# A change to a kernel

A Trainium2 kernel in raw Bass. Each change is traced through the code before it is run; then its result is given, and at the end why.

## The inputs

From the reference program:

~~~python
kernel_name = 'mk_cond_seq_d2_seqx_r4_622d43'
~~~

The reference program's inputs, by name, type and shape:

~~~text
x: float32 [8, 256, 512]
itok_B_17_1546: int32 [8]
itok_B_1_2: int32 [8]
_lenS: int32 [8]
L0_cond_Wq: float32 [512, 512]
L0_cond_Wk: float32 [512, 512]
L0_cond_Wv: float32 [512, 512]
L0_cond_Wp: float32 [512, 512]
L0_cond_bp: float32 [512]
L0_cond_cW1: float32 [512, 2048]
L0_cond_cb1: float32 [2048]
L0_cond_cW2: float32 [2048, 512]
L0_cond_cb2: float32 [512]
L0_cond_mW1: float32 [1024, 2048]
L0_cond_mb1: float32 [2048]
L0_cond_mW2: float32 [2048, 512]
L0_cond_mb2: float32 [512]
L1_cond_W_down: float32 [3, 512, 256]
L1_cond_b_down: float32 [3, 256]
L1_cond_W_up: float32 [3, 256, 512]
L1_cond_b_up: float32 [3, 512]
L1_cond_ln_w: float32 [3, 512]
L1_cond_ln_b: float32 [3, 512]
~~~

## The kernel

This version passes the check below. Parts that the changes do not touch are left out, as marked.

~~~python
from contextlib import ExitStack
import concourse.bass as bass
from concourse import mybir
F32 = mybir.dt.float32
F32R = mybir.dt.float32r
I32 = mybir.dt.int32
ACT = mybir.ActivationFunctionType
ALU = mybir.AluOpType
AX_X = mybir.AxisListType.X
P = 128
LN_EPS = 1e-5
KB = 1024
def build(nc, x, codes, experts, Wq, Wk, Wv, Wp, bp, cW1, cb1, cW2, cb2, mW1, mb1, mW2, mb2,
          W_down, b_down, W_up, b_up, ln_w, ln_b, out):
    B, T, V = x.shape
    H = cW1.shape[1]
    E, _, BN = W_down.shape
    SEQ = 2
    TB = SEQ * T
    NB = B // SEQ
    NBAT = NB // 2
    KT = V // P
    TT = TB // P
    TS = T // P
    MT = BN // P
# ... lines 26 to 31 left out
    out_rows = out.rearrange("b t v -> (b t) v")
# ... lines 33 to 49 left out
    for _, n in BIAS:
# ... lines 51 to 54 left out
    with ExitStack() as ctx:
        sb = lambda name, shape, dt=F32: ctx.enter_context(nc.sbuf_tensor(name, shape, dt))
        sem = lambda name: ctx.enter_context(nc.semaphore(name))
        arena = sb("arena", [P, 220 * 256])
# ... lines 59 to 61 left out
        ident = sb("ident", [P, P])
        bias = sb("bias", [P, NROW])
        bd_all = sb("bd_all", [P, B * MT])
        bu_all = sb("bu_all", [P, B * KT])
        BD, BU, NCOL = NROW, NROW + B * MT, NROW + B * (MT + KT)
        codes_i = sb("codes_i", [P, B], I32)
        codes_f = sb("codes_f", [P, B])
        feat_i = sb("feat_i", [P, KT], I32)
        feat_f = sb("feat_f", [P, KT])
        cb_all = sb("cb_all", [P, NB, KT, SEQ])
        exp_i = sb("exp_i", [1, B], I32)
        exp_n = sb("exp_n", [1, B])
        exp_f = sb("exp_f", [1, B])
        exp_id = sb("exp_id", [1, B], I32)
        mx = sb("mx", [P, TT])
        nmx = sb("nmx", [P, TT])
        rsum = sb("rsum", [P, TT])
        rinv = sb("rinv", [P, TT])
        stat = sb("stat", [P, TT, 6])
        mv = sb("mv", [P, TT, 2])
# ... lines 82 to 88 stand in the diff
        ta_hi = at("ta_hi", X0, [P, 7, 2, TB], F32R)
        ta_lo = at("ta_lo", X0 + 28 * KB, [P, 7, 2, TB], F32R)
        tc_hi = at("tc_hi", Y0, [P, 7, 2, TB], F32R)
        tc_lo = at("tc_lo", Y0 + 28 * KB, [P, 7, 2, TB], F32R)
        hid_hi = [at(f"hid_hi{i}", o, [P, 2, 2, 2, TB], F32R) for i, o in enumerate((Y0, X0))]
        hid_lo = [at(f"hid_lo{i}", o + 16 * KB, [P, 2, 2, 2, TB], F32R) for i, o in enumerate((Y0, X0))]
        w2_hi = [at(f"w2_hi{i}", o + 32 * KB, [P, 2, 2, V], F32R) for i, o in enumerate((Y0, X0))]
        w2_lo = [at(f"w2_lo{i}", o + 40 * KB, [P, 2, 2, V], F32R) for i, o in enumerate((Y0, X0))]
        w1_hi = [at(f"w1_hi{i}", W1H + o * KB, [P, 7, 2, P], F32R) for i, o in enumerate((18, 0))]
        w1_lo = [at(f"w1_lo{i}", W1H + (o + 7) * KB, [P, 7, 2, P], F32R) for i, o in enumerate((18, 0))]
# ... lines 99 to 101 left out
        w2_raw = at("w2_raw", W2R, [P, 2, 2, V])
        sbc = at("sbc", SB0, [P, 3, 4, TB])
        acc = at("acc", ACC0, [P, KT, 2 * TB])
        xf = at("xf", R0, [P, 2, KT, TB])
        x_blk = [at(f"x_blk{i}", o, [P, KT * TB]) for i, o in enumerate((W2R, X0 + 48 * KB))]
        x_hi = at("x_hi", X0, [P, 2, KT, TB], F32R)
        x_lo = at("x_lo", X0 + 16 * KB, [P, 2, KT, TB], F32R)
        y_hi = [at(f"y_hi{i}", o, [P, KT, TB], F32R) for i, o in enumerate((X0 + 32 * KB, Y0 + 32 * KB))]
        y_lo = [at(f"y_lo{i}", o, [P, KT, TB], F32R) for i, o in enumerate((X0 + 40 * KB, Y0 + 40 * KB))]
        probs = at("probs", X0 + 48 * KB, [P, 2, TT, T])
        aw_hi = [at(f"aw_hi{i}", Y0 + o * KB, [P, KT * V], F32R) for i, o in enumerate((0, 16))]
        aw_lo = [at(f"aw_lo{i}", Y0 + o * KB, [P, KT * V], F32R) for i, o in enumerate((8, 24))]
        pT_hi = [at(f"pT_hi{i}", o, [P, SEQ, TS * T], F32R) for i, o in enumerate((Y0 + 48 * KB, SB0))]
# ... lines 115 to 118 left out
        sjunk = at("sjunk", X0 + 24 * KB, [P, 5, 2, V])
# ... lines 120 to 138 left out
        ln_p = [at(f"ln_p{k}", o, [P, SEQ, 2, V]) for k, o in enumerate((W2R, Y0, Y0 + 48 * KB, X0))]
        z_last = at("z_last", R0, [P, SEQ, TT, V])
        def z_tile(n, t):
            if n >= 2 * NBAT - 2:
                return z_last[:, n % 2, t, :]
            return acc[:, t, n % 2 * TB:(n % 2 + 1) * TB]
        ps = [ctx.enter_context(nc.psum_tensor(f"bank{i}", [P, 512], F32)) for i in range(8)]
        wq_in, wk_in, wv_in = ([sem(f"w{w}_in{t}") for t in range(KT)] for w in "qkv")
        wp_in, bias_in, codes_in, experts_in, bd_in = (sem(n) for n in (
            "wp_in", "bias_in", "codes_in", "experts_in", "bd_in"))
        proj_out, xd_out, xr_in = sem("proj_out"), sem("xd_out"), sem("xr_in")
        x_in = [sem(f"x_in{i}") for i in range(2)]
        aw_in = [sem(f"aw_in{s}") for s in range(3)]
        bu_in, xf_done, xb_done = sem("bu_in"), sem("xf_done"), sem("xb_done")
        w1_in = [sem(f"w1_in{s}") for s in range(2)]
        w2_in = [sem(f"w2_in{s}") for s in range(2)]
        e_in = [[sem(f"e_in{t}_{s}") for s in range(2)] for t in range(3)]
        pre_in = [sem(f"pre_in{s}") for s in range(3)]
        pre_out = [sem(f"pre_out{s}") for s in range(3)]
        ln_in = [sem(f"ln_in{s}") for s in range(2)]
        stored = [sem(f"stored{s}") for s in range(2)]
        wtr_mm, fold_mm, bias_mm, v_mm, s_mm, pT_mm, down_mm, up_mm, l2_mm = (sem(n) for n in (
            "wtr_mm", "fold_mm", "bias_mm", "v_mm", "s_mm", "pT_mm", "down_mm", "up_mm",
            "l2_mm"))
        y_mm, pv_mm, x_h, ao_done = ([sem(f"{n}{k}") for k in range(KT)] for n in ("y_mm", "pv_mm", "x_h", "ao_done"))
        z_done = [sem(f"z_done{p}") for p in range(2)]
        p1_mm, p2_mm, p3_mm, p4_mm, p5_mm, p6_mm, p7_mm = (sem(f"p{i}_mm") for i in range(1, 8))
        wtr_hi, wp_h, fold_hi, y_h, v_h, pT_h, exp_done, w1_h1, w1_h2, w2_h, e_h, xp_h, h3_h, t_hi = (
            sem(n) for n in ("wtr_hi", "wp_h", "fold_hi", "y_h", "v_h", "pT_h", "exp_done", "w1_h1",
                             "w1_h2", "w2_h", "e_h", "xp_h", "h3_h", "t_hi"))
        wtr_lo, wp_l, fold_lo, x_l, y_l, v_l, pT_l, w1_l1, w1_l2, w2_l, e_l, xp_l, h3_l, t_lo = (
            sem(n) for n in ("wtr_lo", "wp_l", "fold_lo", "x_l", "y_l", "v_l", "pT_l", "w1_l1", "w1_l2", "w2_l",
                             "e_l", "xp_l", "h3_l", "t_lo"))
        s1_done, s2_done, s5_done, c11_done, c12_done, c22_done, c21_done = (sem(n) for n in (
            "s1_done", "s2_done", "s5_done", "c11_done", "c12_done", "c22_done", "c21_done"))
        g_done = {k: sem(f"g{k}_done") for k in ("11", "12", "22", "21")}
        hid_h = {k: sem(f"hid_h{k}") for k in ("11", "12", "22", "21")}
        hid_l = {k: sem(f"hid_l{k}") for k in ("11", "12", "22", "21")}
        s_step, t_step, evac, resid_done, clip_done = (sem(n) for n in (
            "s_step", "t_step", "evac", "resid_done", "clip_done"))
        consts, iotas, ident_ready, bias_ready, ids_step, ids_ready, cb_step = (sem(n) for n in (
# ... lines 180 to 186 stand in the diff
        chunk_of = lambda i: (i + NQ - 3) % NQ if i >= 2 * NQ else i % NQ
        quad = lambda b, i: QB * b + i
        has_l2 = lambda i: 0 <= i < QB and phase_of(i) != 1
        l2_of = lambda b, i: RB * b + (i if i < NQ else i - NQ)
        T_ORDER = ("B11", "B21", "T1", "B22", "T2", "T3", "T4")
        T_NO = {n: k for k, n in enumerate(T_ORDER)}
        W_NO = {n: k for k, n in enumerate(("A11", "A12", "S1", "S2", "A22", "S3", "S4"))}
        BANKS = ((4, 5, 3), (0, 1, 2))
        Y_BANK, S_BANK, V_BANK = (4, 4, 4, 0), (0, 0, 0, 4), (4, 4, 0, 4)
        E_STAGE = ((0, 0, 0, 0, 0, 0, 0, 0), (0, 0, 1, 1, 2, 2, 0, 0))
# ... lines 197 to 202 stand in the diff
            return nc.tensor.matmul(dst, w_h, a_l, start=False, stop=stop, **kw)
        raws = ((wq_raw, wq_in), (wk_raw, wk_in), (wv_raw, wv_in))
        T_SEQ = ((0, 0), (1, 0), (0, 1), (1, 1), (0, 2), (1, 2), (0, 3), (1, 3), (2, 0), (2, 1), (2, 2), (2, 3))
        def load_weight_tile(queue, i, d):
            dst, landed = raws[i]
            cols = slice(d * P, (d + 1) * P)
            queue.dma_start(dst[:, :, cols], square[i][:, :, cols]).then_inc(landed[d], 16)
        def pe_prologue(pe):
            pe.wait_ge(ident_ready, 1)
            for _ in range(8):
                nc.tensor.transpose(ps[7][:, 0:P], ident[:, :], ident[:, :])
            def weight_tile(c):
# ... lines 215 to 219 left out
                for k in range(KT):
                    last = nc.tensor.transpose(ps[4 + c % 4][:, k * P:(k + 1) * P], src[:, k, d * P:(d + 1) * P],
                                               ident[:, :])
                last.then_inc(wtr_mm, 1)
            def fold_scores(d):
                pe.wait_ge(wtr_lo, 2 * d + 2)
                for m in range(KT):
                    last = mm3(ps[m][:, :], wt_hi[0][:, d, m * P:(m + 1) * P], wt_lo[0][:, d, m * P:(m + 1) * P],
                               wt_hi[1][:, d, :], wt_lo[1][:, d, :], d == 0, d == KT - 1)
                    if d == KT - 1:
                        last.then_inc(fold_mm, 1)
            def fold_values(m):
                for k in range(KT):
# ... lines 233 to 235 left out
                    last = mm3(ps[4 + m][:, :], wt_hi[2][:, k, m * P:(m + 1) * P], wt_lo[2][:, k, m * P:(m + 1) * P],
                               wp_hi[:, k, :], wp_lo[:, k, :], k == 0, k == KT - 1)
                last.then_inc(fold_mm, 1)
# ... lines 239 to 252 left out
        def pe_bias(pe):
# ... lines 254 to 256 left out
            nc.tensor.transpose(ps[3][:, 0:NCOL], bias_rows[0:NCOL, :], ident[0:NCOL, 0:NCOL]).then_inc(bias_mm, 1)
        def pe_y(pe, n):
# ... lines 259 to 267 left out
            for k, tiles in steps:
# ... lines 269 to 273 left out
                for j in tiles:
# ... lines 275 to 283 left out
                    last = mm3(ps[Y_BANK[n] + j][:, :], aw_hi[0][:, w], aw_lo[0][:, w], x_hi[:, i, k, :],
                               x_lo[:, i, k, :], k == 0, k == KT - 1)
                    if k == KT - 1:
                        last.then_inc(y_mm[j], 1)
        def pe_scores(pe, n):
            i = n % 2
            pe.wait_ge(y_l, 4 * n + 4)
            for t in range(TT):
# ... lines 292 to 296 left out
                elif n == 2:
                    pe.wait_ge(y_l, 12 + (2, 3, 0, 1).index(t) + 1)
                elif t < 2:
                    pe.wait_ge(h3_l, 2 + t + 1)
                else:
                    pe.wait_ge(z_cent, t + 1)
                seq = slice(t // TS * T, (t // TS + 1) * T)
                for k in range(KT):
                    last = mm3(ps[S_BANK[n] + t][:, 0:T], y_hi[i][:, k, t * P:(t + 1) * P],
                               y_lo[i][:, k, t * P:(t + 1) * P], x_hi[:, i, k, seq], x_lo[:, i, k, seq],
                               k == 0, k == KT - 1)
                last.then_inc(s_mm, 1)
        def pe_values(pe, n):
# ... lines 310 to 315 left out
            for t in range(TT):
# ... lines 317 to 325 left out
                for k in range(KT):
                    last = mm3(ps[V_BANK[n] + t][:, :], x_hi[:, i, k, t * P:(t + 1) * P],
                               x_lo[:, i, k, t * P:(t + 1) * P], aw_hi[1][:, k * V:(k + 1) * V],
                               aw_lo[1][:, k * V:(k + 1) * V], k == 0, k == KT - 1)
                last.then_inc(v_mm, 1)
        def pe_probs_T(pe, n):
            i = n % 2
            for b in range(SEQ):
                if n < 2:
                    pe.wait_ge(exp_done, 4 + 2 * i + b + 1)
                else:
                    pe.wait_ge(z_cent, 4 + 2 * i + b + 1)
                pe.wait_ge(probs_done, TT * n + (b + 1) * TS)
                for u in range(TS):
                    for s in range(TS):
                        last = nc.tensor.transpose(ps[2 * i + b][:, u * T + s * P:u * T + (s + 1) * P],
                                                   probs[:, i, b * TS + s, u * P:(u + 1) * P], ident[:, :])
                last.then_inc(pT_mm, 1)
        def pe_attend(pe, n):
            i = n % 2
            bank0 = 0 if i else 4
            for b in range(SEQ):
                pe.wait_ge(pT_l, 2 * n + b + 1)
                for e in range(KT):
# ... lines 350 to 353 left out
                    for u in range(TS):
                        w = b * TS + u
                        last = mm3(ps[bank0 + e][:, b * T:(b + 1) * T], vv_hi[i][:, w, e * P:(e + 1) * P],
                                   vv_lo[i][:, w, e * P:(e + 1) * P], pT_hi[i][:, b, u * T:(u + 1) * T],
                                   pT_lo[i][:, b, u * T:(u + 1) * T], u == 0, u == TS - 1)
                    if b == SEQ - 1:
                        last.then_inc(pv_mm[e], 1)
# ... lines 361 to 378 left out
        def pe_down(pe, n, parts=(0, 1)):
            bb, pp = divmod(n, 2)
            b0 = (0, 4, 0, 2)[n]
            (d_hi, d_lo), (p_hi, p_lo) = e_dn[n], xp[n]
            by_part = [(m, s) for m in parts for s in range(SEQ)]
            for m, s in sorted(by_part, key=lambda a: a[1]) if n == 2 * NBAT - 1 else by_part:
                if s == 0:
                    if n == 0:
                        pe.wait_ge((c21_done, c11_done)[m], QB)
                    elif n == 1:
                        pe.wait_ge(z_cent, m + 1)
# ... lines 390 to 394 left out
                for k in range(KT):
                    if m == 0:
                        pe.wait_ge(xp_l, 4 * n + k + 1)
                    w = slice(k * BN + m * P, k * BN + (m + 1) * P)
                    last = mm3(ps[b0 + m][:, s * T:(s + 1) * T], d_hi[:, s, w], d_lo[:, s, w],
                               p_hi[:, k, s * T:(s + 1) * T], p_lo[:, k, s * T:(s + 1) * T],
                               k == 0, k == KT - 1)
                if s == SEQ - 1:
                    last.then_inc(down_mm, 1)
        def pe_up(pe, n):
            bb, pp = divmod(n, 2)
            b0 = 0 if pp else 4
            (u_hi, u_lo), (t_hi3, t_lo3) = e_up[n], h3[n]
            def token_tile(t):
                if n == 0:
                    pe.wait_ge(y_l, 8 + t + 1)
                elif n == 1:
                    pe.wait_ge(v_l, 8 + t + 1)
                elif n == 2:
                    if t < 2:
                        pe.wait_ge((c21_done, c11_done)[t], QB * NBAT - 1)
                    else:
                        pe.wait_ge(evac, 8 * RB * NBAT)
# ... lines 418 to 438 stand in the diff
                    up_tile(t)
        def pe_mlp(pe, b):
            def l1(i, bank, w, t, start):
                hi, lo = (tc_hi, tc_lo) if phase_of(i) == 2 else (ta_hi, ta_lo)
# ... lines 443 to 445 left out
                for k in range(2):
                    last = mm3(ps[BANKS[i % 2][bank]][:, :], w1_hi[i % 2][:, W_NO[w], k, :],
                               w1_lo[i % 2][:, W_NO[w], k, :], hi[:, T_NO[t], k, :], lo[:, T_NO[t], k, :],
                               start and k == 0, k == 1, skip_group_check=True)
                return last
            def first(i, which):
# ... lines 452 to 459 left out
                elif which == 2:
# ... lines 461 to 489 left out
            def l2(i, k):
# ... lines 491 to 504 left out
                for c in range(2):
                    w = slice(j * P, (j + 1) * P)
                    last = mm3(ps[6 + k % 2][:, :], w2_hi[reg][:, slot, c, w], w2_lo[reg][:, slot, c, w],
                               hid_hi[reg][:, slot, c, t, :], hid_lo[reg][:, slot, c, t, :], c == 0, c == 1)
                last.then_inc(l2_mm, 1)
# ... lines 510 to 539 left out
        def act_w1_first(act, b, i, part):
            g = quad(b, i)
            sf = s_g if i == 1 else s_f
            a11, a12, _, _ = raw_blocks(i)
# ... lines 544 to 580 left out
        def act_s(act, b, i, which):
            g = quad(b, i)
            landed, bank, tile, key, done = {1: (p1_mm, 0, 0, "11", s1_done), 2: (p6_mm, 0, 1, "12", s2_done),
# ... lines 584 to 586 left out
            act_copy(sbc[:, i % 3, tile, :], ps[BANKS[i % 2][bank]][:, :]).then_inc(done, 1)
        def act_evac(act, b, k):
            r = l2_of(b, 0)
            t, j = divmod(k, KT)
            bank = ps[6 + k % 2]
# ... lines 592 to 602 left out
        def act_gelu(act, b, i, key):
            g, r = quad(b, i), l2_of(b, i)
            c, t, tile = TILE[key]
            col = (MB1 if phase_of(i) else CB1) + 2 * chunk_of(i) + c
            kw = dict(bias=bias[:, col:col + 1])
            dst = sbc[:, i % 3, tile, :]
            if key == "21" and phase_of(i) == 0:
                act_slot_free(act, b, i, key)
                act.wait_ge(p4_mm, g + 1)
                last = nc.scalar.activation(dst, ps[BANKS[i % 2][0]][:, :], ACT.Gelu, **kw)
                last.then_inc(c21_done, 1)
# ... lines 614 to 617 left out
        def act_hid(act, b, i, key):
# ... lines 619 to 627 left out
            elif b:
                act.wait_ge(z_done[1], 4 * b)
# ... lines 630 to 635 left out
        def t_source(which, name):
            if which == 0:
                return ao[:, int(name[2]) - 1, 2 * (int(name[1]) - 1):2 * int(name[1]), :]
            tok = int(name[2]) - 1
# ... lines 640 to 662 left out
        def act_tiles(act, landed, n0, bank0, dst, done, tiles=range(4)):
# ... lines 664 to 670 left out
        def act_exps(act, n):
            i = n % 2
            for t in range(TT):
                act.wait_ge(nmax_done, TT * n + t + 1)
                nc.scalar.activation(probs[:, i, t, :], ps[S_BANK[n] + t][:, 0:T], ACT.Exp, bias=nmx[:, t:t + 1], scale=SCALE,
                                     accum_out=rsum[:, t:t + 1]).then_inc(exp_done, 1)
# ... lines 677 to 681 left out
        def act_ao(act, n):
            if n == 2:
                for p in range(2):
                    act.wait_ge(stored[p], 64)
# ... lines 686 to 689 left out
        def act_expert_piece(act, bb, k):
            pp, part, s = k // 4, k // 2 % 2, k % 2
# ... lines 692 to 700 left out
            elif n == 1:
                if part:
                    act.wait_ge(up_mm, 4)
# ... lines 704 to 717 left out
        def act_xp(act, n):
            bb, pp = divmod(n, 2)
            for j in range(KT):
# ... lines 721 to 727 left out
                act_copy(xp[n][0][:, j, :], acc[:, j, pp * TB:(pp + 1) * TB]).then_inc(xp_h, 1)
        def act_up_bias(act, n):
            bb, pp = divmod(n, 2)
            for j in range(KT):
                act.wait_ge(xp_l, 4 * n + j + 1)
                for s in range(SEQ):
                    c0 = (2 * n + s) * KT + j
                    part = acc[:, j, pp * TB + s * T:pp * TB + (s + 1) * T]
                    last = nc.scalar.activation(part, part, ACT.Identity, bias=bu_all[:, c0:c0 + 1])
                last.then_inc(xb_done, 1)
        def act_down(act, n, parts=(0, 1)):
            bb, pp = divmod(n, 2)
            bank0 = (0, 4, 0, 2)[n]
            for m in parts:
# ... lines 742 to 752 left out
                for s in range(SEQ):
                    c0 = (2 * n + s) * MT + m
                    cols = slice(s * T, (s + 1) * T)
                    bank = ps[bank0 + m]
                    nc.scalar.activation(h3[n][0][:, m, cols], bank[:, cols], ACT.Gelu, bias=bd_all[:, c0:c0 + 1])
                    last = nc.scalar.activation(gel[n][:, m, cols], bank[:, cols], ACT.Gelu,
                                                bias=bd_all[:, c0:c0 + 1])
                last.then_inc(h3_h, 1)
# ... lines 761 to 899 left out
        def act_expert_last(act):
# ... lines 901 to 906 left out
            act_down(act, 2 * bb)
            for k in (6, 7):
                act_expert_piece(act, bb, k)
            act_down(act, 2 * bb + 1)
# ... lines 911 to 935 stand in the diff
                dve.wait_ge(y_h, 4 * n + c + 1)
                sub(y_lo[n % 2][:, j, :], ps[Y_BANK[n] + j][:, :], y_hi[n % 2][:, j, :]).then_inc(y_l, 1)
        def dve_tiles(dve, hi_sem, n0, bank0, hi, lo, lo_sem, tiles=range(4)):
            for k in tiles:
                dve.wait_ge(hi_sem, n0 + k + 1)
                sub(lo(k), ps[bank0 + k][:, :], hi(k)).then_inc(lo_sem, 1)
        def dve_s(dve, b, i):
# ... lines 943 to 949 left out
            nc.vector.tensor_tensor(sf[:, 0, :, :], a21, a22, ALU.add).then_inc(s_step, 1)
            nc.vector.tensor_tensor(sf[:, 2, :, :], a11, a21, ALU.subtract).then_inc(s_step, 1)
            dve.wait_ge(s_step, 4 * g + 1)
            nc.vector.tensor_tensor(sf[:, 1, :, :], sf[:, 0, :, :], a11, ALU.subtract).then_inc(s_step, 1)
            dve.wait_ge(s_step, 4 * g + 3)
            nc.vector.tensor_tensor(sf[:, 3, :, :], a12, sf[:, 1, :, :], ALU.subtract).then_inc(s_step, 1)
        def dve_w1_first(dve, b, i, parts=(0, 1, 2)):
            g = quad(b, i)
            a11, a12, _, _ = raw_blocks(i)
# ... lines 959 to 976 left out
        def dve_s_pre(dve, b, i, which):
            g = quad(b, i)
            landed, bank, tile, done = {1: (p1_mm, 0, 0, s1_done), 2: (p6_mm, 0, 1, s2_done),
# ... lines 980 to 986 left out
            nc.vector.tensor_tensor(dst, ps[BANKS[i % 2][bank]][:, :], dst, ALU.add).then_inc(done, 1)
        in_count = lambda b, i: sum(1 for q in range(2 * NQ + 3, QB) if q % 3 == i % 3) * b + sum(
            1 for q in range(2 * NQ + 3, i + 1) if q % 3 == i % 3)
        def dve_c21_pre(dve, b, i):
# ... lines 991 to 994 left out
            nc.vector.tensor_tensor(dst, ps[BANKS[i % 2][0]][:, :], dst, ALU.add).then_inc(c21_done, 1)
        def dve_c(dve, b, i, key):
            g = quad(b, i)
            first, landed, bank, tile, done = {"11": (s1_done, p2_mm, 1, 0, c11_done),
# ... lines 999 to 1003 left out
            nc.vector.tensor_tensor(dst, ps[BANKS[i % 2][bank]][:, :], dst, ALU.add).then_inc(done, 1)
# ... lines 1005 to 1011 left out
        def dve_evac(dve, b, i, k):
            r = l2_of(b, i)
            t, j = divmod(k, KT)
            bank = ps[6 + k % 2]
# ... lines 1016 to 1022 left out
            if r % RB == RB - 1:
                nc.vector.scalar_tensor_tensor(out=dst, in0=bank[:, :], scalar=bias[:, MB2 + j:MB2 + j + 1], in1=dst,
                                               op0=ALU.add, op1=ALU.add).then_inc(evac, 1)
            else:
                nc.vector.tensor_tensor(dst, bank[:, :], dst, ALU.add).then_inc(evac, 1)
# ... lines 1028 to 1055 left out
        def dve_resid(dve, b, t):
# ... lines 1057 to 1064 left out
            nc.vector.tensor_tensor(dst, dst, xf[:, t, :, :], ALU.add).then_inc(resid_done, 1)
        def dve_clip(dve, n, tiles=range(4)):
# ... lines 1067 to 1071 left out
        def dve_x_lo(dve, n, tiles=range(4)):
# ... lines 1073 to 1075 left out
        def dve_x_blocks(dve, n, k):
# ... lines 1077 to 1080 left out
            nc.vector.transpose(xf[:, n % 2, k, :], src[:, k * TB:(k + 1) * TB]).then_inc(xf_done, 1)
# ... lines 1082 to 1105 left out
        def dve_expert_piece(dve, bb, k):
            pp, part, s = k // 4, k // 2 % 2, k % 2
# ... lines 1108 to 1110 left out
        def dve_xp(dve, n, tiles=range(4)):
            pp = n % 2
            for j in tiles:
                dve.wait_ge(xp_h, 4 * n + j + 1)
                sub(xp[n][1][:, j, :], acc[:, j, pp * TB:(pp + 1) * TB], xp[n][0][:, j, :]).then_inc(xp_l, 1)
# ... lines 1116 to 1119 left out
        def dve_norm(dve, n, halves=(0, 1)):
            bb, pp = divmod(n, 2)
            bank0 = 0 if pp else 4
            if n:
                dve.wait_ge(z_done[(n - 1) % 2], 4 * ((n - 1) // 2) + 4)
            dve.wait_ge(ln_in[pp], 64 * (bb + 1))
            for h in halves:
                tiles = (2 * h, 2 * h + 1)
                for t in tiles:
                    dve.wait_ge(up_mm, 4 * n + t + 1)
                    nc.vector.bn_stats(stat[:, t, :], ps[bank0 + t][:, :]).then_inc(st_done, 1)
                for t in tiles:
                    dve.wait_ge(st_done, 4 * n + t + 1)
                    nc.vector.bn_aggr(mv[:, t, :], stat[:, t, :]).then_inc(ag_done, 1)
                dve.wait_ge(ag_done, 4 * n + 2 * h + 2)
                nc.vector.tensor_scalar_add(veps[:, 2 * h:2 * h + 2],
                                            mv[:, 2 * h:2 * h + 2, 1:2].rearrange("p t o -> p (t o)"), LN_EPS)\
                    .then_inc(ve_done, 1)
                for t in tiles:
                    nc.vector.scalar_tensor_tensor(out=z_tile(n, t), in0=ps[bank0 + t][:, :], scalar=mv[:, t, 0:1],
                                                   in1=ln_p[n][:, t // TS, 0, :], op0=ALU.subtract, op1=ALU.mult)\
                        .then_inc(z_cent, 1)
                dve.wait_ge(rstd_done, 2 * n + h + 1)
                for t in tiles:
                    dve.wait_ge(z_cent, 4 * n + t + 1)
# ... lines 1145 to 1200 stand in the diff
            nc.vector.tensor_scalar(exp_n[:, :], exp_i[:, :], 0.0, float(E), ALU.is_lt, ALU.mult).then_inc(ids_step, 1)
            dve.wait_ge(ids_step, 1)
            nc.vector.tensor_tensor(exp_f[:, :], exp_n[:, :], exp_i[:, :], ALU.add).then_inc(ids_step, 1)
            dve.wait_ge(ids_step, 2)
            nc.vector.tensor_scalar(exp_id[:, :], exp_f[:, :], 0.0, float(E - 1), ALU.max, ALU.min)\
                .then_inc(ids_ready, 1)
            dve.wait_ge(ident_ready, 1)
            for c, (i, d) in enumerate(T_SEQ):
# ... lines 1209 to 1213 left out
            cols = lambda k: slice(k * V, (k + 1) * V)
            dve_tiles(dve, fold_hi, 0, 0, lambda k: aw_hi[0][:, cols(k)], lambda k: aw_lo[0][:, cols(k)], fold_lo)
            values = lambda tiles: dve_tiles(dve, fold_hi, KT, 4, lambda k: aw_hi[1][:, cols(k)],
                                             lambda k: aw_lo[1][:, cols(k)], fold_lo, tiles)
# ... lines 1218 to 1492 left out
        def pool_program(pool):
            nc.gpsimd.memset(ident[:, :], 0.0).then_inc(iotas, 1)
            nc.gpsimd.iota(feat_i[:, :], pattern=[[P, KT]], base=0, channel_multiplier=1).then_inc(iotas, 1)
            pool.wait_ge(iotas, 2)
            nc.gpsimd.affine_select(out=ident[:, :], in_=ident[:, :], compare_op=ALU.not_equal, fill=1.0, base=0,
# ... lines 1498 to 1509 stand in the diff
            g = quad(b, i)
            src = (cw1[:, 0:KT, :], mw1[:, 0:KT, :], mw1[:, KT:2 * KT, :])[phase_of(i)]
            c = chunk_of(i) * 2 * P
            sp.dma_start(w1_raw[:, i % 2, :, :], src[:, :, c:c + 2 * P]).then_inc(w1_in[i % 2], 16)
# ... lines 1514 to 1518 left out
        def load_x_blocks(sp, n):
            rows = x_rows[n * TB:(n + 1) * TB, :].rearrange("(c t) (k f) -> t k c f", t=32, k=KT)
            dst = x_blk[0 if n == 0 else 1]
            for q in range(4):
                for k in range(KT):
                    sp.dma_start(dst[32 * q:32 * q + 32, k * TB:(k + 1) * TB].rearrange("p (c f) -> p c f", f=32),
                                 rows[:, k, :, 32 * q:32 * q + 32]).then_inc(x_in[n % 2], 16)
        def load_piece(sp, bb, k):
            pp, part, s = k // 4, k // 2 % 2, k % 2
            stage = E_STAGE[bb][k]
            e = expert_id(sp, 4 * bb + 2 * pp + s)
            if part:
                sp.dma_start(e_raw[stage][:, s, :].rearrange("p (k n) -> p k n", k=MT),
                             up_v[:, bass.ds(e * MT, MT), :]).then_inc(e_in[stage][s], 16)
# ... lines 1533 to 1535 left out
        def load_norm(sp, n):
            bb, pp = divmod(n, 2)
            for s in range(SEQ):
                e = expert_id(sp, 4 * bb + 2 * pp + s)
                for i, src in enumerate(ln_v):
                    sp.dma_start(ln_p[n][:, s, i, :], src[bass.ds(e, 1), :].to_broadcast([P, V])).then_inc(ln_in[pp], 16)
        def store_pair(sp, n):
            bb, pp = divmod(n, 2)
# ... lines 1544 to 1549 stand in the diff
                    sp.wait_ge(w1_l2, 2 * quad(b, it) + 2)
                    load_w1(sp, b, it + 2)
                if has_l2(it):
                    r = l2_of(b, it)
                    if it in (0, 1, 2 * NQ, 2 * NQ + 1):
# ... lines 1555 to 1565 left out
                if b and it == 4:
                    sp.wait_ge(up_mm, 8 * b)
# ... lines 1568 to 1595 left out
        def sync_program(sp):
# ... lines 1597 to 1602 left out
            for b in range(B):
                e = expert_id(sp, b)
                sp.dma_start(bias_rows[BD + b * MT:BD + (b + 1) * MT, :], bdown_v[bass.ds(e * MT, MT), :]).then_inc(bd_in, 16)
# ... lines 1606 to 1615 left out
            for b in range(1, NBAT):
# ... lines 1617 to 1623 left out
                for h in range(2):
                    cols = slice(h * half, (h + 1) * half)
                    sp.dma_start(aw_hi[0][:, cols].bitcast(F32), proj_hi[:, 0, cols]).then_inc(aw_in[2 * h], 16)
                    sp.dma_start(aw_lo[0][:, cols].bitcast(F32), proj_lo[:, 0, cols]).then_inc(aw_in[2 * h], 16)
# ... lines 1628 to 1636 left out
                store_pair(sp, 2 * b - 2)
# ... lines 1638 to 1643 left out
                store_pair(sp, 2 * b - 1)
# ... lines 1645 to 1648 left out
            load_piece(sp, bb, 3)
            sp.wait_ge(p3_mm, QB * NBAT)
            load_norm(sp, 2 * bb)
            for s in range(SEQ):
                sp.wait_ge(e_l, 8 * bb + s + 1)
# ... lines 1654 to 1663 stand in the diff
            sync_program(sp)
        @block.gpsimd
        def _(pool):
            pool_program(pool)
        @block.scalar
        def _(act):
            act_program(act)
        @block.vector
        def _(dve):
            dve_program(dve)
        @block.tensor
        def _(pe):
# ... lines 1676 to 1695 left out
~~~

## The check

Each version is built for the chip and then run in the instruction-level simulator with its race detector on. The run must end, and the outputs must be finite and agree with the reference within bounds. A version can fail by a data race, a semaphore race, a deadlock, NaN or inf, wrong values, a read of memory that it has not written, or a refusal by the build. The simulator fills memory that was never written with NaN and refuses most reads of bytes that still belong to an earlier tile. The race detector takes semaphore waits and drains, with what follows from them, as order. Queue order serves between TensorE's matmuls and transposes, except in the row-tile case below; on another engine it does not order a compute instruction's write after an earlier compute instruction's read, whatever the distance. It also counts as data races, when nothing orders them, two engines on one PSUM bank and 32-partition quadrant, reads included; two matmuls from different row tiles of one tiling mode into one bank and quadrant; and two Pool instructions in which different Q7 cores both read or both write the same 16 partitions, the cores being counted from each operand's start partition. A wait on an engine's compute instruction covers its earlier compute instructions. Most reads of SBUF or PSUM bytes last written under another tensor's name are refused, padding included.

## Change 1, to the kernel above

~~~diff
--- before.py
+++ after.py
@@ -82,7 +82,9 @@
         veps = sb("veps", [P, TT])
         rstd = sb("rstd", [P, TT])
         mhalf = sb("mhalf", [P, TT])
-        ssum = sb("ssum", [P, 2 * TT])
+        stat_last = sb("stat_last", [P, 2, 6])
+        veps_last = sb("veps_last", [P, 2 * TT])
+        rstd_last = sb("rstd_last", [P, 2 * TT])
         nmean = sb("nmean", [P, 2 * TT])
         ssq = sb("ssq", [P, 2 * TT])
         warm = sb("warm", [P, 1])
@@ -180,7 +182,8 @@
             "consts", "iotas", "ident_ready", "bias_ready", "ids_step", "ids_ready", "cb_step"))
         max_done, nmax_done, rinv_done, probs_done = (sem(n) for n in (
             "max_done", "nmax_done", "rinv_done", "probs_done"))
-        sum_done, nmean_done, ssq_done = sem("sum_done"), sem("nmean_done"), sem("ssq_done")
+        nmean_done, ssq_done, half_done, pool_done = (sem(n) for n in ("nmean_done", "ssq_done", "half_done", "pool_done"))
+        scaled = sem("scaled")
         st_done, ag_done, ve_done, rstd_done, z_cent = (sem(n) for n in (
             "st_done", "ag_done", "ve_done", "rstd_done", "z_cent"))
         phase_of = lambda i: i // NQ
@@ -197,6 +200,7 @@
         E_LANDS = ((1, 1, 2, 2, 3, 3, 4, 4), (5, 5, 1, 1, 1, 1, 6, 6))
         E_RANK = ((0, 1, 2, 3, 4, 5, 6, 7), (0, 1, 4, 5, 2, 3, 6, 7))
         TILE = {"11": (0, 0, 0), "12": (0, 1, 1), "22": (1, 1, 2), "21": (1, 0, 3)}
+        LAST_BANK = (3, 4)
         def mm3(dst, w_h, w_l, a_h, a_l, start, stop, **kw):
             nc.tensor.matmul(dst, w_l, a_h, start=start, stop=False, **kw)
             nc.tensor.matmul(dst, w_h, a_h, start=False, stop=False, **kw)
@@ -418,21 +422,33 @@
                 else:
                     pe.wait_ge(h3_l, 4 + t + 1)
                 pe.wait_ge(xb_done, 4 * n + 4)
+                split = n == 2 * NBAT - 1 and t == TT - 1
+                if split:
+                    pe.wait_ge(z_cent, 4 * n - 3)
                 for k in range(KT):
-                    nc.tensor.matmul(ps[b0 + t][:, k * P:(k + 1) * P],
-                                     acc[:, k, pp * TB + t * P:pp * TB + (t + 1) * P], ident[:, :],
-                                     is_transpose=True, start=k == 0, stop=True, skip_group_check=True)
+                    bank = ps[LAST_BANK[k // 2]] if split else ps[b0 + t]
+                    nc.tensor.matmul(bank[:, k * P:(k + 1) * P], acc[:, k, pp * TB + t * P:pp * TB + (t + 1) * P],
+                                     ident[:, :], is_transpose=True, start=k == 0 or split and k == 2, stop=True,
+                                     skip_group_check=True)
             def up_tile(t):
                 s, tok = t // TS, slice(t * P, (t + 1) * P)
                 if t == 0:
                     pe.wait_ge(h3_l, 2 * n + 2)
                 pe.wait_ge(e_l, 8 * bb + E_RANK[bb][4 * pp + 2 + s] + 1)
-                for m in range(MT):
-                    w = slice(m * V, (m + 1) * V)
-                    last = mm3(ps[b0 + t][:, :], t_hi3[:, m, tok], t_lo3[:, m, tok], u_hi[:, s, w],
-                               u_lo[:, s, w], False, True, skip_group_check=True)
-                last.then_inc(up_mm, 1)
-            for tiles in (range(TT),) if bb + 1 < NBAT else ((0, 1), (2, 3)):
+                halves = tuple(zip(LAST_BANK, (0, V // 2), (V // 2, V)))
+                for bank, c0, c1 in halves if n == 2 * NBAT - 1 and t == TT - 1 else ((b0 + t, 0, V),):
+                    for m in range(MT):
+                        w = slice(m * V + c0, m * V + c1)
+                        last = mm3(ps[bank][:, c0:c1], t_hi3[:, m, tok], t_lo3[:, m, tok], u_hi[:, s, w],
+                                   u_lo[:, s, w], False, True, skip_group_check=True)
+                    last.then_inc(up_mm, 1)
+            if n == 2 * NBAT - 1:
+                groups = tuple((t,) for t in range(TT))
+            elif bb + 1 < NBAT:
+                groups = (range(TT),)
+            else:
+                groups = ((0, 1), (2, 3))
+            for tiles in groups:
                 for t in tiles:
                     token_tile(t)
                 for t in tiles:
@@ -911,25 +927,33 @@
             act_up_bias(act, 2 * bb + 1)
             act_stats(act)
         A_STAT = ((0, 2), (0, 3), (1, 0), (1, 1), (1, 2))
-        D_STAT = ((1, 3),)
         A_NO = {pt: c for c, pt in enumerate(A_STAT)}
+        def act_scale(act, pp, t):
+            n = 2 * NBAT - 2 + pp
+            act.wait_ge(z_cent, 4 * n + t + 1)
+            act.wait_ge(rstd_done, R_NO[(pp, t)])
+            nc.scalar.activation(z_tile(n, t), z_tile(n, t), ACT.Identity, scale=rstd_last[:, column(pp, t)])\
+                .then_inc(scaled, 1)
         def act_stats(act):
             for c, (pp, t) in enumerate(A_STAT):
                 col = slice(TT * pp + t, TT * pp + t + 1)
                 bank = ps[(0 if pp else 4) + t][:, :]
                 act.wait_ge(up_mm, 4 * (2 * NBAT - 2 + pp) + t + 1)
-                nc.scalar.activation(sjunk[:, c, 0, :], bank, ACT.Identity, accum_out=ssum[:, col]).then_inc(sum_done, 1)
-                act.wait_ge(sum_done, c + 1)
-                nc.scalar.activation(nmean[:, col], ssum[:, col], ACT.Copy, scale=-1.0 / V).then_inc(nmean_done, 1)
+                nc.scalar.activation(sjunk[:, c, 0, :], bank, ACT.Identity, scale=-1.0 / V,
+                                     accum_out=nmean[:, col]).then_inc(nmean_done, 1)
                 act.wait_ge(nmean_done, c + 1)
                 nc.scalar.activation(sjunk[:, c, 1, :], bank, ACT.Square, bias=nmean[:, col],
                                      accum_out=ssq[:, col]).then_inc(ssq_done, 1)
+                if c >= 2 and c != 3:
+                    act_scale(act, 0 if c == 2 else 1, 2)
         def act_program(act):
             act_prologue(act)
             for b in range(NBAT):
                 act_attention(act, b)
                 act_mlp(act, b, b + 1 < NBAT)
             act_expert_last(act)
+            act.wait_ge(half_done, 2)
+            store_last(act, 1, TT - 1, RIGHT)
         sub = lambda dst, a, hi: nc.vector.tensor_tensor(dst, a, hi.bitcast(F32), ALU.subtract)
         def dve_y(dve, n):
             for c, j in enumerate((2, 3, 0, 1) if n == 3 else range(KT)):
@@ -1145,56 +1169,64 @@
                     nc.vector.scalar_tensor_tensor(out=z_tile(n, t), in0=z_tile(n, t), scalar=rstd[:, t:t + 1],
                                                    in1=ln_p[n][:, t // TS, 1, :], op0=ALU.mult, op1=ALU.add)\
                         .then_inc(z_done[pp], 1)
-        R_TILE = ((0, 2), (0, 3), (1, 0), (1, 1), (1, 3), (1, 2))
-        R_NO = {pt: 4 * NBAT - 3 + c + 1 for c, pt in enumerate(R_TILE)}
+        L_TILE = A_STAT + ((1, 3),)
+        R_NO = {pt: 4 * NBAT - 3 + c + 1 for c, pt in enumerate(L_TILE)}
+        column = lambda pp, t: slice(TT * pp + t, TT * pp + t + 1)
         def dve_eps_last(dve, pp, t):
-            one = slice(t, t + 1)
-            if (pp, t) in A_NO:
-                col = slice(TT * pp + t, TT * pp + t + 1)
-                dve.wait_ge(ssq_done, A_NO[(pp, t)] + 1)
-                nc.vector.tensor_scalar(veps[:, one], ssq[:, col], 1.0 / V, LN_EPS, ALU.mult, ALU.add).then_inc(ve_done, 1)
-            else:
-                seen = 8 * NBAT - 6 + D_STAT.index((pp, t)) + 1
-                dve.wait_ge(up_mm, 8 * NBAT - TT + t + 1)
-                nc.vector.bn_stats(stat[:, t, :], ps[t][:, :]).then_inc(st_done, 1)
-                dve.wait_ge(st_done, seen)
-                nc.vector.bn_aggr(mv[:, t, :], stat[:, t, :]).then_inc(ag_done, 1)
-                dve.wait_ge(ag_done, seen)
-                nc.vector.tensor_scalar_add(veps[:, one], mv[:, t, 1:2], LN_EPS).then_inc(ve_done, 1)
+            dve.wait_ge(ssq_done, A_NO[(pp, t)] + 1)
+            nc.vector.tensor_scalar(veps_last[:, column(pp, t)], ssq[:, column(pp, t)], 1.0 / V, LN_EPS, ALU.mult, ALU.add)\
+                .then_inc(ve_done, 1)
+        FULL, LEFT, RIGHT = slice(0, V), slice(0, V // 2), slice(V // 2, V)
+        HALF = tuple(zip(LAST_BANK, (LEFT, RIGHT)))
+        def dve_half_stats(dve, h):
+            bank, cols = HALF[h]
+            dve.wait_ge(up_mm, 8 * NBAT + h)
+            nc.vector.bn_stats(stat_last[:, h, :], ps[bank][:, cols]).then_inc(st_done, 1)
+        def dve_aggr_last(dve, t):
+            seen = 8 * NBAT - 6
+            dve.wait_ge(st_done, seen + 2)
+            nc.vector.bn_aggr(mv[:, t, :], stat_last[:, :, :]).then_inc(ag_done, 1)
+            dve.wait_ge(ag_done, seen + 1)
+            nc.vector.tensor_scalar_add(veps_last[:, column(1, t)], mv[:, t, 1:2], LN_EPS).then_inc(ve_done, 1)
         def dve_cent_last(dve, pp, t):
             n = 2 * NBAT - 2 + pp
-            mean = nmean[:, TT * pp + t:TT * pp + t + 1] if (pp, t) in A_NO else mv[:, t, 0:1]
-            nc.vector.scalar_tensor_tensor(out=z_tile(n, t), in0=ps[(0 if pp else 4) + t][:, :], scalar=mean,
-                                           in1=ln_p[n][:, t // TS, 0, :],
-                                           op0=ALU.add if (pp, t) in A_NO else ALU.subtract, op1=ALU.mult)\
-                .then_inc(z_cent, 1)
-        def dve_out_last(dve, pp, t):
+            nc.vector.scalar_tensor_tensor(out=z_tile(n, t), in0=ps[(0 if pp else 4) + t][:, :], scalar=nmean[:, column(pp, t)],
+                                           in1=ln_p[n][:, t // TS, 0, :], op0=ALU.add, op1=ALU.mult).then_inc(z_cent, 1)
+        def dve_cent_halves(dve, t):
+            n = 2 * NBAT - 1
+            for bank, cols in HALF:
+                nc.vector.scalar_tensor_tensor(out=z_tile(n, t)[:, cols], in0=ps[bank][:, cols], scalar=mv[:, t, 0:1],
+                                               in1=ln_p[n][:, t // TS, 0, cols], op0=ALU.subtract, op1=ALU.mult)\
+                    .then_inc(z_cent, 1)
+        def out_last(engine, pp, t, cols):
+            n = 2 * NBAT - 2 + pp
+            return engine.scalar_tensor_tensor(out=z_tile(n, t)[:, cols], in0=z_tile(n, t)[:, cols],
+                                               scalar=rstd_last[:, column(pp, t)], in1=ln_p[n][:, t // TS, 1, cols],
+                                               op0=ALU.mult, op1=ALU.add)
+        def dve_out_last(dve, pp, t, cols=FULL):
             n = 2 * NBAT - 2 + pp
             dve.wait_ge(rstd_done, R_NO[(pp, t)])
-            dve.wait_ge(z_cent, 4 * n + t + 1)
-            nc.vector.scalar_tensor_tensor(out=z_tile(n, t), in0=z_tile(n, t), scalar=rstd[:, t:t + 1],
-                                           in1=ln_p[n][:, t // TS, 1, :], op0=ALU.mult, op1=ALU.add)\
-                .then_inc(z_done[pp], 1)
+            dve.wait_ge(z_cent, 4 * n + t + (2 if cols is RIGHT else 1))
+            out_last(nc.vector, pp, t, cols).then_inc(z_done[pp] if cols is FULL else half_done, 1)
         def dve_norm_last(dve):
-            bb = NBAT - 1
-            def finish(pp, t):
-                dve_eps_last(dve, pp, t)
-                dve_cent_last(dve, pp, t)
-                dve_out_last(dve, pp, t)
-            finish(0, 2)
-            finish(0, 3)
-            dve.wait_ge(z_done[0], 4 * bb + 4)
+            dve_eps_last(dve, 0, 2)
+            dve_cent_last(dve, 0, 2)
+            dve_eps_last(dve, 0, 3)
+            dve_cent_last(dve, 0, 3)
+            dve_out_last(dve, 0, 3)
             dve.wait_ge(ln_in[1], 64 * NBAT)
-            dve_eps_last(dve, 1, 0)
-            dve_cent_last(dve, 1, 0)
-            dve_out_last(dve, 1, 0)
-            finish(1, 1)
-            for t in (3, 2):
+            for t in (0, 1):
                 dve_eps_last(dve, 1, t)
-            for t in (2, 3):
                 dve_cent_last(dve, 1, t)
-            for t in (2, 3):
                 dve_out_last(dve, 1, t)
+            dve_half_stats(dve, 0)
+            dve_eps_last(dve, 1, 2)
+            dve_cent_last(dve, 1, 2)
+            dve_half_stats(dve, 1)
+            dve_aggr_last(dve, TT - 1)
+            dve_cent_halves(dve, TT - 1)
+            dve_out_last(dve, 1, 3, LEFT)
+            dve_out_last(dve, 1, 3, RIGHT)
         def dve_prologue(dve):
             nc.vector.memset(mhalf[:, :], -0.5).then_inc(consts, 1)
             dve.wait_ge(experts_in, 16)
@@ -1498,12 +1530,26 @@
                                     pattern=[[-1, P]], channel_multiplier=1).then_inc(ident_ready, 1)
             pool.wait_ge(consts, 1)
             halves = [slice(2 * h, 2 * h + 2) for h in range(2)]
-            singles = [slice(t, t + 1) for t in range(TT)]
             for n in range(NB - 1):
-                last = (halves[0],) + tuple(singles[t] for _, t in R_TILE)
-                for c, part in enumerate(halves if n < NB - 2 else last):
+                for c, part in enumerate(halves if n < NB - 2 else halves[0:1]):
                     pool.wait_ge(ve_done, 2 * n + c + 1)
                     nc.gpsimd.tensor_tensor(rstd[:, part], veps[:, part], mhalf[:, part], ALU.pow).then_inc(rstd_done, 1)
+            def power(pp, t):
+                pool.wait_ge(ve_done, R_NO[(pp, t)])
+                nc.gpsimd.tensor_tensor(rstd_last[:, column(pp, t)], veps_last[:, column(pp, t)], mhalf[:, 0:1], ALU.pow)\
+                    .then_inc(rstd_done, 1)
+            def finish(c, pp, t):
+                n = 2 * NBAT - 2 + pp
+                pool.wait_ge(scaled, c)
+                nc.gpsimd.tensor_tensor(z_tile(n, t), z_tile(n, t), ln_p[n][:, t // TS, 1, :], ALU.add).then_inc(pool_done, 1)
+            power(0, 2)
+            power(0, 3)
+            power(1, 0)
+            finish(1, 0, 2)
+            power(1, 1)
+            power(1, 2)
+            power(1, 3)
+            finish(2, 1, 2)
         def expert_id(sp, seq):
             return sp.value_load(exp_id[0:1, seq:seq + 1], min_val=0, max_val=E - 1)
         def load_w1(sp, b, i):
@@ -1544,6 +1590,10 @@
             for t in range(TT):
                 sp.wait_ge(z_done[pp], 4 * bb + t + 1)
                 sp.dma_start(out_rows[n * TB + t * P:n * TB + (t + 1) * P, :], z_tile(n, t)).then_inc(stored[pp], 16)
+        def store_last(queue, pp, t, cols):
+            n = 2 * NBAT - 2 + pp
+            queue.dma_start(out_rows[n * TB + t * P:n * TB + (t + 1) * P, cols], z_tile(n, t)[:, cols])\
+                .then_inc(stored[pp], 16)
         def sync_mlp(sp, b):
             for it in range(QB + 2):
                 if it + 2 < QB:
@@ -1654,10 +1704,22 @@
                 load_piece(sp, bb, 6 + s)
             sp.wait_ge(l2_mm, 8 * (RB * NBAT - 1))
             load_norm(sp, 2 * bb + 1)
-            store_pair(sp, 2 * bb)
-            store_pair(sp, 2 * bb + 1)
-            for pp in range(2):
-                sp.wait_ge(stored[pp], 64 * NBAT)
+            for t in (0, 1):
+                sp.wait_ge(z_done[0], 4 * bb + t + 1)
+                store_last(sp, 0, t, FULL)
+            sp.wait_ge(z_done[0], 4 * bb + 3)
+            store_last(sp, 0, 3, FULL)
+            sp.wait_ge(pool_done, 1)
+            store_last(sp, 0, 2, FULL)
+            for t in (0, 1):
+                sp.wait_ge(z_done[1], 4 * bb + t + 1)
+                store_last(sp, 1, t, FULL)
+            sp.wait_ge(half_done, 1)
+            store_last(sp, 1, 3, LEFT)
+            sp.wait_ge(pool_done, 2)
+            store_last(sp, 1, 2, FULL)
+            sp.wait_ge(stored[0], 64 * NBAT)
+            sp.wait_ge(stored[1], 64 * NBAT + 16)
         block = ctx.enter_context(nc.Block())
         @block.sync
         def _(sp):
~~~

### Trace

1. The diff, hunk by hunk.
   - Buffers: `ssum` goes; `stat_last`, `veps_last`, `rstd_last` arrive.
   - Semaphores: `sum_done` goes; `half_done`, `pool_done`, `scaled` arrive.
   - `LAST_BANK = (3, 4)`.
   - `pe_up`: tile 3 of the last pair is split over banks 3 and 4, and the tile groups change.
   - ACT: `act_scale` is new, `nmean` comes straight from the accumulator, and a final store runs on ACT's queue.
   - DVE: `dve_norm_last` is reordered, with half statistics and half outputs.
   - Pool: `power` and `finish` replace the per-tile loop.
   - SP: `store_last` calls replace the last two `store_pair` calls, with new final totals.

2. Sizes. `(0, 4, 0, 2)[n]` and the two rows of `E_STAGE` fit NBAT=2, NB=4, B=8, TT=4, KT=4, MT=2, V=512, T=256. The last pair is n=3 (bb=1, pp=1, b0=0).

3. Space. The arena takes 220*256*4 = 225280 bytes. The Trainium skill gives 224 KiB (229376 bytes) active per partition, so 4096 remain outside the arena if none is reserved. Printed small buffers before the change: `ident` 512, `bias` at most 320 (NCOL=NROW+48 must fit 128 rows), `bd_all` 64, `bu_all` 128, codes 64, features 32, `cb_all` 128, four expert rows 128, `mx` to `rinv` 64, `stat` 96, `mv` 32, `veps`/`rstd`/`mhalf` 48, `ssum`/`nmean`/`ssq` 96, `warm` 4. That is 1716, under 2000 with padding to 32. The change adds 48+32+32-32 = 80. Lines 59 to 61 are unseen. On the printed lines about 2 KiB stays free.

4. PE, `token_tile(3)` at n=3. Columns k=0,1 go to bank 3 and k=2,3 to bank 4. `start=k==0 or split and k==2` starts each bank once, so k=3 does not clear k=2's bits, and clearing bits in bank 4 does not touch bank 3. The later `mm3(..., False, True)` adds onto columns 0:256 of bank 3 and 256:512 of bank 4, where fp32 transposes set the written bits. `w = slice(m * V + c0, m * V + c1)` picks matching columns of `u_hi`, 256 wide.

5. Who may still read bank 4? It held tile 0 of pair 2 (b0=4). `pe.wait_ge(z_cent, 4 * n - 3)` waits for 9. Pairs 0 and 1 give 8, so 9 is pair 2's tile 0 centring, DVE's last read of that bank; its `bn_stats` came earlier on DVE. ACT's pair 2 statistics use banks 6 and 7. Bank 3's former user, down of n=3 (b0=2), is covered by `h3_l >= 8`. No bank conflict here.

6. Could that wait form a cycle? Centring 9 needs `up_mm` 10, from pair 2's group (0, 1), issued before `pe_up(3)`. The groups (0,),(1,),(2,),(3,) keep the old waits in ascending order, and the `h3_l >= 8` wait in `up_tile(0)` is unchanged. DVE's half 0 of pair 2 needs `rstd_done` 5 from Pool, which still runs n=0,1 fully and `halves[0:1]` at n=2. No cycle.

7. `up_mm`: pair 3 adds 1+1+1+2, giving 13,14,15,16,17. `act_stats` asks for 13,14,15 on tiles 0 to 2. `dve_half_stats` asks for `8 * NBAT + h` = 16 (bank 3), then 17 (bank 4). During the first, PE writes only bank 4. The counts fit.

8. `ve_done` stands at 5 after pair 2's first half. DVE then issues eps for (0,2),(0,3),(1,0),(1,1),(1,2), and `dve_aggr_last`: 6 to 11. `R_NO` = 5+c+1 over `L_TILE` gives the same order, and Pool's six `power` calls follow it, so `rstd_done` is 6 to 11 likewise. The old order had (1,3) before (1,2); both sides moved together.

9. `z_cent` is 10 after pair 2's first half. (0,2) makes 11, (0,3) 12, (1,0) 13, (1,1) 14, (1,2) 15, the halves 16 and 17. `act_scale` waits 11 and 15; `dve_out_last` waits 12, 13, 14, 16, and 17 for `RIGHT`. All match.

10. `st_done` and `ag_done` are 10 before the halves. The aggregation waits `seen + 2` = 12 and `ag_done` 11. `stat_last` is fully written before `bn_aggr` reads its two groups of six. Writing `mv[:, 3, :]` follows reads from pair 1; is that write ordered, since DVE's queue does not order it? `dve_norm(2)` waits `z_done[1]` >= 4, which covers pair 1's reads; pair 2 uses only tiles 0 and 1 of `mv`. Closed.

11. The removed `dve.wait_ge(z_done[0], 4 * bb + 4)` stood before pair 3's reuse of `veps` and `rstd`. The new columns `column(pp, t)` are one per tile, written once and read after their semaphores. `z_done[0]` now ends at 7, so a wait for 8 would hang; the printed dve and SP waits for it are gone. Waits in unseen lines cannot be read.

12. ACT. `accum_out=nmean` with scale -1/V sums -x/V, the negative mean; the Trainium skill says the accumulator adds the results after the function. `Square` waits `nmean_done` c+1. DVE reads `nmean` after `ssq_done` c+1, which covers it and ACT's bank reads. `scale=rstd_last[...]` is a [128,1] pointer operand, which the engine takes. `act_scale` follows c=2 for (0,2) and c=4 for (1,2).

13. Deadlock across ACT, Pool and DVE. `finish(1, 0, 2)` holds Pool until `scaled` 1, which needs rstd 6, `z_cent` 11 and `up_mm` 13. DVE's `dve_out_last(1, 0)` needs rstd 8, issued before that finish. rstd 9 comes after it, and ACT's scale does not need DVE past (0,2). Scale (1,2) needs `z_cent` 15 and rstd 10; DVE's centring 15 needs only `up_mm` 16 and `ssq_done` 5 beforehand. `power(1, 3)` precedes `finish(2, ...)`. No cycle.

14. `finish` data. `z_tile` was written by ACT and waited through `scaled`. `ln_p` landed under DVE's `ln_in[0]` and `ln_in[1]` waits of 128, reached through `z_cent`. Operands are SBUF fp32 from partition 0, so each Q7 core keeps its own partitions. Result: (x-mean)*w*rstd+b, the same value.

15. Stores. `z_done[0]`: 5, 6 then 7 for tile 3. `z_done[1]`: 5, 6. `half_done` 1 is left, 2 right; `pool_done` 1 and 2 are the two tile 2s. Each store waits for its tile's last writer. The left store reads columns the `RIGHT` update does not write. `stored[1]`: 64 from pair 1 plus five stores = 144 = `64 * NBAT + 16`; `stored[0]`: 128. ACT and SP both add to `stored[1]`, but 144 is the full sum, so it cannot be met early.

16. Names. `RIGHT`, `column`, `R_NO` and `store_last` are assigned before the engine programs run in the block. `cols is RIGHT` compares the same slice object.

17. Weighing. No fault follows from the printed lines. The riskiest new access is PE's write of bank 4 beside pair 2's statistics, closed by `pe.wait_ge(z_cent, 4 * n - 3)`. The remaining doubt is unseen lines that might use a removed name or wait. The forecast is a pass.

Verdict before the run: it passes the check (chance of passing: 88 in 100).

### Result

The version passed the check. It also gave the right result on a Trainium2 chip.

## Why change 1 passed

A near version failed with a data race:

~~~text
PsumBankConflict: PSUM bank conflict (core 0): Activation READ(bank6) and the earlier DVE READ(bank6) both use PSUM bank 6, partitions 0-31, and nothing orders them: the earlier instruction is DVE instruction #1361 and engine Activation is only synchronized with DVE instructions through #1347.
[cut]
~~~

From that version to this one (the hunks that bear on the fault; 4 others are left out):

~~~diff
--- before.py
+++ after.py
@@ -1182,11 +1191,12 @@
         def dve_cent_last(dve, pp, t):
             n = 2 * NBAT - 2 + pp
-            if (pp, t) in A_NO:
-                dve.wait_ge(nmean_done, A_NO[(pp, t)] + 1)
-            mean = nmean[:, column(pp, t)] if (pp, t) in A_NO else mv[:, t, 0:1]
-            nc.vector.scalar_tensor_tensor(out=z_tile(n, t), in0=ps[(0 if pp else 4) + t][:, :], scalar=mean,
-                                           in1=ln_p[n][:, t // TS, 0, :],
-                                           op0=ALU.add if (pp, t) in A_NO else ALU.subtract, op1=ALU.mult)\
-                .then_inc(z_cent, 1)
+            nc.vector.scalar_tensor_tensor(out=z_tile(n, t), in0=ps[(0 if pp else 4) + t][:, :], scalar=nmean[:, column(pp, t)],
+                                           in1=ln_p[n][:, t // TS, 0, :], op0=ALU.add, op1=ALU.mult).then_inc(z_cent, 1)
+        def dve_cent_halves(dve, t):
+            n = 2 * NBAT - 1
+            for bank, cols in HALF:
+                nc.vector.scalar_tensor_tensor(out=z_tile(n, t)[:, cols], in0=ps[bank][:, cols], scalar=mv[:, t, 0:1],
+                                               in1=ln_p[n][:, t // TS, 0, cols], op0=ALU.subtract, op1=ALU.mult)\
+                    .then_inc(z_cent, 1)
         def out_last(engine, pp, t, cols):
             n = 2 * NBAT - 2 + pp
@@ -1194,27 +1204,26 @@
                                                scalar=rstd_last[:, column(pp, t)], in1=ln_p[n][:, t // TS, 1, cols],
                                                op0=ALU.mult, op1=ALU.add)
-        FULL, LEFT, RIGHT = slice(0, V), slice(0, V // 2), slice(V // 2, V)
         def dve_out_last(dve, pp, t, cols=FULL):
             n = 2 * NBAT - 2 + pp
             dve.wait_ge(rstd_done, R_NO[(pp, t)])
-            dve.wait_ge(z_cent, 4 * n + t + 1)
+            dve.wait_ge(z_cent, 4 * n + t + (2 if cols is RIGHT else 1))
             out_last(nc.vector, pp, t, cols).then_inc(z_done[pp] if cols is FULL else half_done, 1)
         def dve_norm_last(dve):
+            dve_eps_last(dve, 0, 2)
             dve_cent_last(dve, 0, 2)
-            dve_eps_last(dve, 0, 2)
+            dve_eps_last(dve, 0, 3)
             dve_cent_last(dve, 0, 3)
-            dve_eps_last(dve, 0, 3)
+            dve_out_last(dve, 0, 3)
             dve.wait_ge(ln_in[1], 64 * NBAT)
-            dve_cent_last(dve, 1, 0)
-            dve_eps_last(dve, 1, 0)
-            dve_out_last(dve, 0, 3)
-            dve_cent_last(dve, 1, 1)
-            dve_eps_last(dve, 1, 1)
-            dve_out_last(dve, 1, 0)
-            dve_out_last(dve, 1, 1)
+            for t in (0, 1):
+                dve_eps_last(dve, 1, t)
+                dve_cent_last(dve, 1, t)
+                dve_out_last(dve, 1, t)
+            dve_half_stats(dve, 0)
+            dve_eps_last(dve, 1, 2)
             dve_cent_last(dve, 1, 2)
-            dve_eps_last(dve, 1, 2)
-            dve_stats_last(dve, TT - 1)
-            dve_cent_last(dve, 1, 3)
+            dve_half_stats(dve, 1)
+            dve_aggr_last(dve, TT - 1)
+            dve_cent_halves(dve, TT - 1)
             dve_out_last(dve, 1, 3, LEFT)
             dve_out_last(dve, 1, 3, RIGHT)
~~~

The easiest place to break is bank 6, which holds tile (0,2). ACT's `act_stats` reads it twice, with Identity and then with `Square`, and DVE's `dve_cent_last` reads it too. Two reads by different engines in one bank and quadrant conflict. The check's text states that rule, and the Trainium skill's PSUM page says the same of ScalarE and VectorE reads.

The passing code calls `dve_eps_last` before `dve_cent_last`. Its `dve.wait_ge(ssq_done, A_NO[(pp, t)] + 1)` therefore puts DVE's centring after `Square`, ACT's last read of the bank.

The near version centred first, after only `dve.wait_ge(nmean_done, A_NO[(pp, t)] + 1)`. That admits DVE once Identity has finished, while `Square` waits on the same count. The message reports an ACT read and an earlier DVE read of bank 6. The pair is likely `Square` and the centring of (0,2), though the ids are not mapped to source lines.

The near version also read tile 3 whole from one bank, through `dve_cent_last(dve, 1, 3)`. The passing code lets DVE read the left half while PE may still write the right, and `LAST_BANK` puts the halves in separate banks. The printed message does not concern that split.

The trace in hindsight. Step 12 decided it: "DVE reads `nmean` after `ssq_done` c+1, which covers it and ACT's bank reads". That is the order the near version lacked. Step 7 closed the tile 3 split.

Step 13 is false in "centring 15 needs only `up_mm` 16 and `ssq_done` 5 beforehand". DVE's earlier `dve_out_last(dve, 1, t)` calls also need `rstd_done` 8 and 9, and 9 comes after Pool's `finish(1, 0, 2)`. That finish needs `up_mm` 13, `z_cent` 11 and `rstd_done` 6, so there is still no cycle.

Steps 3 and 11 left unseen lines open. The pass settles that space suffices and that no remaining wait needs `z_done[0]` at 8.

To carry over. When a change lets one engine centre a PSUM tile on statistics that another engine computes, check that its wait covers the other engine's last read of that bank, not just the production of the value it needs.
